# A change to a kernel

A Trainium2 kernel in raw Bass for eight cores. Each change is traced through the code before it is run; then its result is given, and at the end why.

## The inputs

From the reference program:

~~~python
kernel_name = 'mk_adj_seq_d4_adj_r2_3fea8d'
~~~

The reference program's inputs, by name, type and shape, before any split over the cores:

~~~text
x: float32 [8, 1024, 256]
adj: int32 [8, 1024, 1024]
L0_gnn_ln1_g: float32 [256]
L0_gnn_ln1_b: float32 [256]
L0_gnn_ln2_g: float32 [256]
L0_gnn_ln2_b: float32 [256]
L0_gnn_wq: float32 [256, 256]
L0_gnn_bq: float32 [256]
L0_gnn_wk: float32 [256, 256]
L0_gnn_bk: float32 [256]
L0_gnn_wv: float32 [256, 256]
L0_gnn_bv: float32 [256]
L0_gnn_wo: float32 [256, 256]
L0_gnn_bo: float32 [256]
L0_gnn_w1: float32 [256, 1024]
L0_gnn_b1: float32 [1024]
L0_gnn_w2: float32 [1024, 256]
L0_gnn_b2: float32 [256]
L1_gnn_W: float32 [512, 256]
L1_gnn_b: float32 [256]
L1_gnn_gamma: float32 [256]
L1_gnn_beta: float32 [256]
L2_gnn_Wq: float32 [256, 256]
L2_gnn_Wk: float32 [256, 256]
L2_gnn_Wv: float32 [256, 256]
L2_gnn_Wo: float32 [256, 256]
L2_gnn_bo: float32 [256]
L2_gnn_gamma: float32 [256]
L2_gnn_beta: float32 [256]
L3_gnn_Wq: float32 [2, 128, 256]
L3_gnn_bq: float32 [2, 128]
L3_gnn_Wk: float32 [2, 128, 256]
L3_gnn_bk: float32 [2, 128]
L3_gnn_Wc: float32 [2, 256, 256]
L3_gnn_ln_g: float32 [2, 256]
L3_gnn_ln_b: float32 [2, 256]
~~~

## The kernel

This version passes the check below. Parts that the changes do not touch are left out, as marked.

~~~python
import concourse.bass as bass
from concourse import mybir
from contextlib import ExitStack
F32 = mybir.dt.float32
F32R = mybir.dt.float32r
I32 = mybir.dt.int32
ALU = mybir.AluOpType
ACT = mybir.ActivationFunctionType
P = 128
D = 256
DC = D // P
BIG = 1.0e30
EPS = 1.0e-5
TURNED_BEFORE = 6
DV = D + 2
class Preload:
    def __init__(self, nc, ctx, N, w1, w2, w_fold, w_dir, gamma, beta, b1, b2):
        self.mask = ctx.enter_context(nc.sbuf_tensor("mask", [P, N // P, N], F32))
        flat = self.mask[:].rearrange("p t n -> p (t n)")
# ... lines 20 to 22 left out
        self.rows = (gamma, beta, b1, b2)
        self.count = 16 * (3 + len(w_fold) + len(self.rows))
        self.col = ctx.enter_context(nc.sbuf_tensor("mlp_col", [P, 2, DC], F32))
        self.b1_col = ctx.enter_context(nc.sbuf_tensor("mlp_b1_col", [P, b1.shape[0] // P], F32))
        self.b2_row = ctx.enter_context(nc.sbuf_tensor("mlp_b2_row", [P, D], F32))
# ... lines 28 to 33 left out
    def load(self, sp):
# ... lines 35 to 37 left out
        gamma, beta, b1, b2 = self.rows
        for dst, src in ((self.col[:, 0, :], gamma), (self.col[:, 1, :], beta), (self.b1_col[:], b1)):
# ... lines 40 to 43 left out
class FirstNorm:
    def __init__(self, nc, ctx, x, z, tiles):
        def sb(name, shape):
            return ctx.enter_context(nc.sbuf_tensor(f"first_{name}", shape, F32))
        self.x, self.z, self.tiles = x, z, tiles
        self.stats, self.mean_var, self.c = sb("stats", [P, tiles, 6]), sb("mean_var", [P, tiles, 2]), sb("c", [P, 4, tiles])
        self.stats_part, self.stats_done, self.c_part, self.c_done, self.z_done = (
            nc.alloc_semaphore(name=f"first_{n}") for n in ("stats_part", "stats_done", "c_part", "c_done", "z_done"))
# ... lines 52 to 71 left out
class AttentionWeights:
    def __init__(self, nc, ctx, tag, wq, wk, wv, wo, bq, bk, bo, gamma, beta, score_scale, preload=None):
        def sb(name, shape, dt=F32):
            return ctx.enter_context(nc.sbuf_tensor(f"{tag}_{name}", shape, dt))
        self.folded = wo is not None
        self.sources, self.bq, self.bk, self.bo, self.gamma, self.beta = [wq, wk, wv] + [wo] * self.folded, bq, bk, bo, gamma, beta
        self.score_scale = score_scale
        self.preload = preload
        self.raw = preload.w_fold if preload else [sb(f"w_raw{i}", [P, DC, w.shape[1]]) for i, w in enumerate(self.sources)]
        QW = D if self.folded else P
        self.wq, self.wv = ([sb(f"{n}_{part}", [P, DC, w], F32R) for part in ("hi", "lo")] for n, w in (("wq", QW), ("wv", D)))
# ... lines 83 to 86 left out
        else:
            self.wk = [sb(f"wk_{part}", [P, DC, P], F32R) for part in ("hi", "lo")]
# ... lines 89 to 92 left out
        self.loads = (0 if preload else len(self.sources)) + 2 + (1 if self.folded else 2)
    def sync(self, sp):
        for raw, w in [] if self.preload else zip(self.raw, self.sources):
            sp.dma_start(raw[:], w.rearrange("(c p) n -> p c n", p=P)).then_inc(self.w_in, 16)
        sp.dma_start(self.gamma_row[:], self.gamma.partition_broadcast(P)).then_inc(self.w_in, 16)
        sp.dma_start(self.beta_row[:], self.beta.partition_broadcast(P)).then_inc(self.w_in, 16)
# ... lines 99 to 103 left out
    def tensor(self, pe, banks):
        pe.wait_ge(self.preload.loaded, self.preload.count)
# ... lines 106 to 112 left out
    def vector(self, dve, piece, banks=None):
# ... lines 114 to 119 left out
                                      self.score_scale if j == 0 else 1.0, None, ALU.mult).then_inc(self.w_part, 1)
            else:
                dve.tensor_scalar(self.raw[0][:], self.raw[0][:], self.score_scale, None, ALU.mult).then_inc(self.w_part, 1)
                dve.tensor_scalar(self.bqk[:, 0:1], self.bqk[:, 0:1], self.score_scale, None, ALU.mult).then_inc(self.w_part, 1)
        else:
            pairs = ([(self.w_fold[0], self.wq), (self.w_fold[1], self.wv)] if self.folded else
                     [(self.raw[0], self.wq), (self.raw[1], self.wk), (self.raw[2], self.wv)])
            full, (hi, lo) = pairs[piece - 1]
            dve.wait_ge(self.w_part, 2 * piece)
# ... lines 129 to 135 stand in the diff
    RING = 3
    QC = [DC if w.folded else 1 for w in weights]
    order = []
    for w, qc in zip(weights, QC):
# ... lines 140 to 146 stand in the diff
        return base[l] + max([i + 1 for i, f in enumerate(order[l]) if f[:len(kind)] == kind], default=0)
    def normed_by(g):
        return g // T * (T - 1) + min(g % T + 1, T - 1)
    with nc.cleanup_on_exit(), ExitStack() as ctx:
        def sb(name, shape, dt=F32):
            return ctx.enter_context(nc.sbuf_tensor(f"att_{name}", shape, dt))
        def pb(name, shape):
            return ctx.enter_context(nc.psum_tensor(f"att_{name}", shape, F32))
        def sem(name):
# ... lines 156 to 165 stand in the diff
        row_max = [sb(f"row_max{j}", [P, 1]) for j in range(2)]
        has_key = [sb(f"has_key{j}", [P, 1]) for j in range(2)]
        inv = sb("inv", [P, 2])
        y = [sb(f"y{j}", [P, D]) for j in range(2)]
        stats, mean_var = sb("stats", [P, 6]), [sb(f"mean_var{j}", [P, 2]) for j in range(2)]
        ln_c = [sb(f"ln_c{j}", [P, 4]) for j in range(2)]
        ps_s = [pb(f"ps_s{j}", [P, N]) for j in range(2)]
        ps_t = pb("ps_t", [P, N])
        ps_o = pb("ps_o", [P, HALF])
        ps_p = pb("ps_p", [P, HALF])
        ring = [ps_p[:], ps_t[:, 0:HALF], ps_t[:, HALF:2 * HALF]]
        names = ("proj_full proj_hi proj_lo ones_made score_full bias_used shifted turned exp_done prob_high prob_low_1 "
                 "prob_low_2 out_full out_read has_key_made inv_made stats_part stats_done rstd_part rstd_done normed new_part "
                 "new_done res_biased last_part last_done")
        (proj_full, proj_hi, proj_lo, ones_made, score_full, bias_used, shifted, turned, exp_done, prob_high, prob_low_1,
         prob_low_2, out_full, out_read, has_key_made, inv_made, stats_part, stats_done, rstd_part, rstd_done, normed, new_part,
         new_done, res_biased, last_part, last_done) = (sem(n) for n in names.split())
        block = ctx.enter_context(nc.Block())
        xs = [x_in, x_other]
        G = L * T
        @block.sync
        def _(sp):
            for w in weights[1:]:
                w.sync(sp)
            out_t = out[0].rearrange("(t p) d -> t p d", p=P)
            for t in range(T):
# ... lines 192 to 195 left out
                sp.dma_start(out_t[t], xs[L % 2][:, t, :]).then_inc(stored, 16)
            sp.wait_ge(stored, 16 * T)
        @block.gpsimd
        def _(pool):
            def p_low(g):
                pool.wait_ge(prob_high, 2 * g + 2)
                for k in (2, 3):
                    part = slice(k * T // 4, (k + 1) * T // 4)
                    pool.tensor_tensor(prob_lo[g % 2][:, part, :], prob[g % 2][:, part, :],
                                       prob_hi[g % 2][:, part, :].bitcast(F32), ALU.subtract).then_inc(prob_low_2, 1)
# ... lines 206 to 219 left out
            def affine(g):
                l, t = divmod(g, T)
                w, new = weights[l], xs[(l + 1) % 2][:, t, :]
# ... lines 223 to 226 left out
            for l, w in enumerate(weights):
                if w.folded:
                    pool.wait_ge(proj_full, place(l, ("X",)))
# ... lines 230 to 239 left out
        def _(act):
            def high(l, i):
                kind, n, w = order[l][i], base[l] + i, weights[l]
                act.wait_ge(proj_full, n + 1)
                ps = ring[n % RING]
                j, bias = kind[1], 0.0
                s = slice(j * HALF, (j + 1) * HALF)
                if kind[0] == "X":
                    dst, src = xT_hi[:, :, 2 * j * P:(2 * j + 2) * P], ps.rearrange("p (c n) -> p c n", c=DC)
                elif kind[0] == "Q":
                    dst, src, bias = qT_hi[:, kind[2], s], ps, 0.0 if w.folded else w.bqk[:, 0:1]
                elif kind[0] == "K":
                    dst, src, bias = kT[l][0][:, 0, s], ps, w.bqk[:, 1:2]
                else:
                    dst, src = v_hi[:, 2 * j:2 * j + 2, 0:D], ps.rearrange("p (t n) -> p t n", n=D)
                act.activation(dst, src, ACT.Identity, bias=bias).then_inc(proj_hi, 1)
            def exps(g):
                for h in range(2):
                    half = slice(h * T // 2, (h + 1) * T // 2)
# ... lines 259 to 261 left out
                    act.activation(prob[g % 2][:, half, :], ps_t[:, h * HALF:(h + 1) * HALF].rearrange("p (t n) -> p t n", n=P),
                                   ACT.Exp).then_inc(exp_done, 1)
                for h in range(2):
                    half = slice(h * T // 2, (h + 1) * T // 2)
# ... lines 266 to 272 left out
            for l in range(L):
                for i in range(EARLY if l else 0, len(order[l])):
                    high(l, i)
                exps(l * T)
                end = (l + 1) * T
                for g in range(l * T, end):
# ... lines 279 to 282 left out
                    if g >= end - EARLY and l + 1 < L:
                        high(l + 1, g - end + EARLY)
        @block.tensor
        def _(pe):
            def three(out, l_hi, l_lo, r_hi, r_lo, n, last):
                pe.matmul(out, l_hi, r_hi, start=(n == 0), stop=False)
                pe.matmul(out, l_hi, r_lo, start=False, stop=False)
                return pe.matmul(out, l_lo, r_hi, start=False, stop=(n == last))
            def fill(l, i):
                kind, n, w, j = order[l][i], base[l] + i, weights[l], order[l][i][1]
                ps = ring[n % RING]
                if n >= RING:
                    pe.wait_ge(proj_lo, n - RING + 1)
# ... lines 296 to 307 left out
                elif kind[0] == "V":
                    if 2 * j >= TURNED_BEFORE or l > 0:
                        pe.wait_ge(proj_lo, place(l, ("X", j)))
                    for r in range(2):
                        ts = slice((2 * j + r) * P, (2 * j + r + 1) * P)
# ... lines 313 to 315 left out
                else:
                    if not w.folded:
                        pe.wait_ge(w.w_part, w.steps)
                    if 4 * j + 2 >= TURNED_BEFORE or l > 0:
                        pe.wait_ge(proj_lo, place(l, ("X", 2 * j + 1)))
                    matrix = w.wq if kind[0] == "Q" else w.wk
                    ws = slice(kind[2] * P, (kind[2] + 1) * P)
                    for c in range(DC):
                        mm = three(ps, matrix[0][:, c, ws], matrix[1][:, c, ws], xT_hi[:, c, s], xT_lo[:, c, s], c, DC - 1)
                mm.then_inc(proj_full, 1)
            def scores(g):
                l, t = divmod(g, T)
                if t == 0:
                    pe.wait_ge(proj_lo, max(place(l, kind) for kind in (("X",), ("K",), ("Q", 0))))
# ... lines 330 to 338 left out
            def turn(g):
                if g % T == 0:
                    pe.wait_ge(proj_lo, base[g // T + 1])
# ... lines 342 to 361 left out
            for l in range(L):
                first, end = l * T, (l + 1) * T
                for i in range(EARLY if l else 0, len(order[l]) - 1):
                    fill(l, i)
                scores(first)
                fill(l, len(order[l]) - 1)
# ... lines 368 to 378 left out
        def _(dve):
            dve.memset(v_hi[:, :, D:D + 1].bitcast(F32), 1.0).then_inc(ones_made, 1)
            dve.memset(v_hi[:, :, D + 1:DV].bitcast(F32), 0.0).then_inc(ones_made, 1)
            dve.memset(v_lo[:, :, D:DV].bitcast(F32), 0.0).then_inc(ones_made, 1)
            inverses = 0
            def low(l, i):
                kind, n, w = order[l][i], base[l] + i, weights[l]
                dve.wait_ge(proj_hi, n + 1)
                ps = ring[n % RING]
                j, bias = kind[1], None
                s = slice(j * HALF, (j + 1) * HALF)
                if kind[0] == "X":
                    s = slice(2 * j * P, (2 * j + 2) * P)
                    dst, src, hi = xT_lo[:, :, s], ps.rearrange("p (c n) -> p c n", c=DC), xT_hi[:, :, s]
                elif kind[0] == "Q":
                    dst, src, hi = qT_lo[:, kind[2], s], ps, qT_hi[:, kind[2], s]
                    bias = None if w.folded else w.bqk[:, 0:1]
                elif kind[0] == "K":
                    dst, src, hi, bias = kT[l][1][:, 0, s], ps, kT[l][0][:, 0, s], w.bqk[:, 1:2]
                else:
                    s = slice(2 * j, 2 * j + 2)
                    dst, src, hi = v_lo[:, s, 0:D], ps.rearrange("p (t n) -> p t n", n=D), v_hi[:, s, 0:D]
                if bias is None:
                    dve.tensor_tensor(dst, src, hi.bitcast(F32), ALU.subtract).then_inc(proj_lo, 1)
                else:
                    dve.scalar_tensor_tensor(dst, src, bias, hi.bitcast(F32), ALU.add, ALU.subtract).then_inc(proj_lo, 1)
            def shift(g):
# ... lines 406 to 408 left out
                dve.tensor_tensor_reduce(score[g % 2][:], ps_s[g % 2][:], mask[:, g % T, :], 1.0, -3.0e38, ALU.add, ALU.max,
# ... lines 410 to 413 left out
            def p_low(g):
                half = slice(0, T // 2)
# ... lines 416 to 418 left out
            def finish(g):
# ... lines 420 to 426 left out
                if weights[l].folded:
# ... lines 428 to 442 left out
            def norm_last(l):
                g = (l + 1) * T - 1
                w, row, new = weights[l], y[g % 2], xs[(l + 1) % 2][:, T - 1, :]
# ... lines 446 to 448 left out
                if l + 1 < L:
                    low(l + 1, EARLY)
# ... lines 451 to 453 left out
            for l in range(L):
                first, end = l * T, (l + 1) * T
                for i in range(EARLY + 1 if l else 0, len(order[l]) - 1):
                    low(l, i)
                shift(first)
                low(l, len(order[l]) - 1)
                shift(first + 1)
                p_low(first)
                for g in range(first, end):
                    if g + 2 < end:
                        shift(g + 2)
                    if g == end - 1 and l + 1 < L:
                        low(l + 1, 1)
# ... lines 467 to 474 left out
                    if g == end - 2 and l + 1 < L:
                        low(l + 1, 0)
                    if l == 0 and g < weights[1].pieces:
                        for w in weights[1:]:
                            w.vector(dve, g)
TINY = 1.0e-13
EARLY_MASKS = 6
def make_mask(dve, mask, t):
# ... lines 483 to 489 stand in the diff
    RING = 4
    HALF = 512
    NEXT = TURNED_BEFORE // 2
    with nc.cleanup_on_exit(), ExitStack() as ctx:
        def sb(name, shape, dt=F32):
            return ctx.enter_context(nc.sbuf_tensor(f"{tag}_{name}", shape, dt))
        def pb(name, shape):
            return ctx.enter_context(nc.psum_tensor(f"{tag}_{name}", shape, F32))
        def sem(name):
            return nc.alloc_semaphore(name=f"{tag}_{name}")
        w_hi, w_lo = w_parts
# ... lines 501 to 507 stand in the diff
        kind1 = [sb(f"kind1_{j}", [P, T, P], F32R) for j in range(2)]
        kind2 = [sb(f"kind2_{j}", [P, T, P], F32R) for j in range(2)]
        cnt, inv = sb("cnt", [P, 2, 1]), sb("inv", [P, 2, 1])
        mean1, mean12, y = sb("mean1", [P, D]), sb("mean12", [P, D]), sb("y", [P, D])
        stats, mean_var, ln_c = sb("stats", [P, 6]), sb("mean_var", [P, 2]), sb("ln_c", [P, 4])
        ring = [pb(f"ring{i}", [P, HALF]) for i in range(RING)]
        ps_o = [pb(f"ps_o{i}", [P, 2, HALF]) for i in range(2)]
        names = ("rows_in kind_const_made ones_made proj_full proj_hi proj_lo kind1_made kind2_part kind2_made out_full out_read "
                 "fin_part stats_done rstd_part rstd_done normed new_part new_done mask_made")
        (rows_in, kind_const_made, ones_made, proj_full, proj_hi, proj_lo, kind1_made, kind2_part, kind2_made, out_full, out_read,
         fin_part, stats_done, rstd_part, rstd_done, normed, new_part, new_done, mask_made) = (sem(n) for n in names.split())
        adj_in = [sem(f"adj_in{j}") for j in range(2)]
        mask_in = sem("mask_in")
        adj_t = adj[0].rearrange("(t p) m -> p t m", p=P)
        block = ctx.enter_context(nc.Block())
        def parts_of(n):
# ... lines 524 to 529 stand in the diff
        @block.sync
        def _(sp):
            for dst, src in ((bias_row, bias), (gamma_row, gamma), (beta_row, beta)):
                sp.dma_start(dst[:], src.partition_broadcast(P)).then_inc(rows_in, 16)
            def load_adj(t):
                sp.dma_start(adj_sb[t % 2][:], adjT[0, t]).then_inc(adj_in[t % 2], 16)
            load_adj(0)
            load_adj(1)
            sp.dma_start(mask[:, EARLY_MASKS:T, :].bitcast(I32), adj_t[:, EARLY_MASKS:T, :]).then_inc(mask_in, 16)
# ... lines 539 to 543 left out
        def _(pool):
            pool.wait_ge(rows_in, 16 * 3)
            for t in range(T):
# ... lines 547 to 554 left out
                if t < T - 1:
                    pool.wait_ge(normed, t + 1)
                    pool.tensor_tensor(x_new[:, t, :], x_new[:, t, :], gamma_row[:], ALU.mult).then_inc(new_part, 1)
                    pool.wait_ge(new_part, t + 1)
                    pool.tensor_tensor(x_new[:, t, :], x_new[:, t, :], beta_row[:], ALU.add).then_inc(new_done, 1)
        @block.scalar
        def _(act):
            def high(n):
                ps, hi, _ = parts_of(n)
                act.wait_ge(proj_full, n + 1)
                act.activation(hi, ps, ACT.Identity).then_inc(proj_hi, 1)
# ... lines 566 to 573 left out
            def normalise(t):
                act.wait_ge(rstd_done, t + 1)
                act.activation(x_new[:, t, :], y[:], ACT.Identity, bias=ln_c[:, 2:3], scale=ln_c[:, 1:2]).then_inc(normed, 1)
            act.wait_ge(kind_const_made, 2)
            for n in range(NP):
                if n in KINDS_AT:
                    make_kind2(KINDS_AT.index(n))
                high(n)
            for t in range(T - 2):
                make_kind2(t + 2)
                normalise(t)
# ... lines 585 to 591 stand in the diff
                pe.matmul(out, l_hi, r_hi, start=(n == 0), stop=False)
                pe.matmul(out, l_hi, r_lo, start=False, stop=False)
                return pe.matmul(out, l_lo, r_hi, start=False, stop=(n == last))
            def turn(n, src, i):
                for c in range(DC):
                    for j in range(2):
                        mm = pe.transpose(ring[n % RING][:, (2 * c + j) * P:(2 * c + j + 1) * P],
                                          src[:, 2 * i + j, c * P:(c + 1) * P], ident[:])
                mm.then_inc(proj_full, 1)
            def turn_next(i):
# ... lines 602 to 607 stand in the diff
                if t >= 2:
                    pe.wait_ge(out_read, t - 1)
                for d, kind in ((0, kind1), (1, kind2)):
                    if d == 1:
                        pe.wait_ge(kind2_made, t + 1)
                    for k in range(T):
                        if t == 0 and d == 0:
                            pe.wait_ge(proj_lo, XB + k + 1)
                        pe.matmul(ps_o[j][:, d, 0:DV], kind[j][:, k, :], y_hi[:, k, d, :], start=(k == 0), stop=False)
                        mm = pe.matmul(ps_o[j][:, d, 0:DV], kind[j][:, k, :], y_lo[:, k, d, :], start=False, stop=(k == T - 1))
                mm.then_inc(out_full, 1)
            pe.wait_ge(ones_made, 3)
            for n in range(NP):
                if n >= RING:
                    pe.wait_ge(proj_lo, n - RING + 1)
                if n < XB:
                    turn(n, x_tok, n)
                else:
                    pe.wait_ge(proj_lo, (n - XB) // 2 + 1)
                    s = slice((n - XB) * P, (n - XB + 1) * P)
                    for c in range(DC):
                        mm = three(ring[n % RING][:].rearrange("p (j n) -> p j n", j=2), xT_hi[:, c, s], xT_lo[:, c, s],
                                   w_hi[:, :, c, :], w_lo[:, :, c, :], c, DC - 1)
                    mm.then_inc(proj_full, 1)
            for t in range(T - 1):
                aggregate(t)
            for i in range(NEXT - 1):
# ... lines 635 to 640 stand in the diff
            dve.memset(kind_const[:, 1:2], 1.0).then_inc(kind_const_made, 1)
            dve.memset(y_hi[:, :, :, D:D + 1].bitcast(F32), 1.0).then_inc(ones_made, 1)
            dve.memset(y_hi[:, :, :, D + 1:DV].bitcast(F32), 0.0).then_inc(ones_made, 1)
            dve.memset(y_lo[:, :, :, D:DV].bitcast(F32), 0.0).then_inc(ones_made, 1)
            def low(n):
                ps, hi, lo = parts_of(n)
                dve.wait_ge(proj_hi, n + 1)
                dve.tensor_tensor(lo, ps, hi.bitcast(F32), ALU.subtract).then_inc(proj_lo, 1)
            def make_kind1(t):
# ... lines 650 to 654 left out
            def finish(t):
# ... lines 656 to 667 left out
                dve.scalar_tensor_tensor(y[:], mean12[:], 0.0, x_tok[:, t, :], ALU.max, ALU.add).then_inc(out_read, 1)
# ... lines 669 to 672 left out
            for n in range(NP):
                if n in KINDS_AT:
                    make_kind1(KINDS_AT.index(n))
                low(n)
                if n in MASKS_AT:
                    dve.wait_ge(mask_in, 16)
                    make_mask(dve, mask, EARLY_MASKS + MASKS_AT.index(n)).then_inc(mask_made, 1)
            dve.wait_ge(rows_in, 16 * 3)
            for t in range(T):
                if t + 2 < T:
                    make_kind1(t + 2)
                if t == T - 1:
                    for i in range(NEXT - 1):
                        low(NP + i)
                finish(t)
            dve.wait_ge(stats_done, T)
            dve.scalar_tensor_tensor(y[:], y[:], mean_var[:, 0:1], gamma_row[:], ALU.subtract, ALU.mult).then_inc(fin_part, 1)
            low(NP + NEXT - 1)
# ... lines 691 to 696 stand in the diff
EARLY_TILES = 2
EDGE = 0.1
Q_PARTS, K_PARTS = (0, 0, 1), (0, 1, 0)
PARTS = len(Q_PARTS)
class HeadsBias:
    def __init__(self, nc, ctx, tag, adj, N):
        def sb(name, shape, dt=F32):
            return ctx.enter_context(nc.sbuf_tensor(f"{tag}_{name}", shape, dt))
        self.N = N
        self.adj_t = adj[0].rearrange("(t p) m -> t p m", p=P)
        self.edges = [sb(f"edges{j}", [P, N]) for j in range(2)]
        self.bias = [sb(f"bias{j}", [P, N]) for j in range(2)]
        self.adj_in = [nc.alloc_semaphore(name=f"{tag}_adj_in{j}") for j in range(2)]
        self.mask_made, self.edge_made, self.bias_made = (
            nc.alloc_semaphore(name=f"{tag}_{n}") for n in ("mask_made", "edge_made", "bias_made"))
# ... lines 712 to 716 left out
    def make_edges(self, act, g, part):
# ... lines 718 to 720 left out
        half = slice(part * self.N // 2, (part + 1) * self.N // 2)
# ... lines 722 to 726 left out
def stack_chunk(sp, stack, parts, order, landed, c, cols):
    heads = slice(c * GROUP, (c + 1) * GROUP)
    for j, part in enumerate(order):
        sp.dma_start(stack[:].bitcast(F32)[j::PARTS, heads, cols], parts[part].bitcast(F32)[:, c, cols]).then_inc(landed, 16)
def heads_project(nc, tag, consts, x_in, x_tok, qT, kT, q_stack, k_stack, qk_in, v, bias, g1, b1, wq, bq, wk, bk, wv, bv, N):
    T = N // P
    HALF = 512
    RING = 7
    SCALE = -float(HD) ** -0.5
    HT = T // 2
    XQ = 4
    SEQ = [("X", 0), ("X", 1), ("K", 0, 0), ("X", 2), ("X", 3), ("K", 0, 1), ("K", 1, 0), ("K", 1, 1), ("Q", 0, 0), ("Q", 1, 0),
           ("V", 0), ("V", 1), ("V", 2), ("V", 3), ("Q", 0, 1), ("Q", 1, 1)]
    AT = {tile: n for n, tile in enumerate(SEQ)}
    with nc.cleanup_on_exit(), ExitStack() as ctx:
        def sb(name, shape, dt=F32):
            return ctx.enter_context(nc.sbuf_tensor(f"{tag}_{name}", shape, dt))
        def sem(name):
            return nc.alloc_semaphore(name=f"{tag}_{name}")
# ... lines 746 to 756 left out
        ident, small = consts
# ... lines 758 to 760 left out
        ring = [ctx.enter_context(nc.psum_tensor(f"{tag}_ring{i}", [P, HALF], F32)) for i in range(RING)]
        ps_c = ctx.enter_context(nc.psum_tensor(f"{tag}_ps_c", [P, HALF], F32))
        names = ("vec_in bv_in ready vec_turned col_made gain_made wide_made shift_qk shift_v by_dim_made sum_made ordered qk_bias_made v_bias_made "
                 "w_scaled w_high w_split full high low stat_part stats_done rstd_part rstd_done z_done_a z_done_d")
        (vec_in, bv_in, ready, vec_turned, col_made, gain_made, wide_made, shift_qk, shift_v, by_dim_made, sum_made, ordered, qk_bias_made, v_bias_made,
         w_scaled, w_high, w_split, full, high, low, stat_part, stats_done, rstd_part, rstd_done, z_done_a, z_done_d) = (sem(n) for n in names.split())
        x_loaded = [sem(f"x_loaded{j}") for j in range(XQ)]
        w_in = [sem(f"w_in{i}") for i in range(3)]
        x_t = x_in[0].rearrange("(t p) d -> p t d", p=P)
        block = ctx.enter_context(nc.Block())
# ... lines 771 to 775 left out
        def _(sp):
            for j in range(XQ):
                part = slice(j * T // XQ, (j + 1) * T // XQ)
                sp.dma_start(x_tok[:, part, :], x_t[:, part, :]).then_inc(x_loaded[j], 16)
                if j == XQ // 2 - 1:
                    sp.dma_start(w_raw[1][:], wk.rearrange("(c p) n -> p c n", p=P)).then_inc(w_in[1], 16)
            for i, w in ((0, wq), (2, wv)):
# ... lines 783 to 786 left out
            for c in range(DC):
                sp.wait_ge(low, AT["K", c, 1] + 1)
                stack_chunk(sp, k_stack, kT, K_PARTS, qk_in[c], c, slice(0, N))
                sp.wait_ge(low, max(AT["K", c, 1], AT["Q", c, 0]) + 1)
                stack_chunk(sp, q_stack, qT, Q_PARTS, qk_in[c], c, slice(0, EARLY_TILES * P))
        @block.gpsimd
        def _(pool):
# ... lines 794 to 799 left out
            for j in range(2):
                half = slice(j * HT, (j + 1) * HT)
# ... lines 802 to 812 left out
        def _(act):
            for i, vector in enumerate((g1, b1, bq, bk)):
                act.dma_start(vec_rows[:, i, :], vector.rearrange("(c p) -> c p", p=P)).then_inc(vec_in, 16)
            def normalise(j):
                act.wait_ge(rstd_done, j + 1)
                for t in range(j * HT, j * HT + HT // 2):
                    act.activation(z[:, t, :], x_tok[:, t, :], ACT.Identity, bias=ln_c[:, 2, t:t + 1],
                                   scale=ln_c[:, 1, t:t + 1]).then_inc(z_done_a, 1)
            normalise(0)
            for n, tile in enumerate(SEQ):
                if tile == ("K", 0, 0):
                    normalise(1)
                if tile[0] == "V":
                    continue
                act.wait_ge(full, n + 1)
                if tile[0] == "X":
                    ts = slice(2 * tile[1] * P, (2 * tile[1] + 2) * P)
                    act.activation(zT_hi[:, :, ts], ring[n % RING][:].rearrange("p (c n) -> p c n", c=DC), ACT.Identity).then_inc(high, 1)
                else:
                    kind, m, k = tile
                    if k == 0 and m == 0:
                        act.wait_ge(qk_bias_made, 1 if kind == "K" else 2)
                    s = slice(k * HALF, (k + 1) * HALF)
                    act.activation((qT, kT)[kind == "K"][0][:, m, s], ring[n % RING][:], ACT.Identity,
                                   bias=qk_bias[:, int(kind == "K"), m:m + 1]).then_inc(high, 1)
                if tile == ("Q", 1, 0):
# ... lines 839 to 841 left out
        def _(pe):
            def three(out, l_hi, l_lo, r_hi, r_lo, n, last):
                pe.matmul(out, l_hi, r_hi, start=(n == 0), stop=False)
                pe.matmul(out, l_hi, r_lo, start=False, stop=False)
                return pe.matmul(out, l_lo, r_hi, start=False, stop=(n == last))
# ... lines 847 to 868 left out
            for n, tile in enumerate(SEQ):
                kind = tile[0]
                ps = ring[n % RING]
                if n >= RING:
                    pe.wait_ge(low, n - RING + 1)
# ... lines 874 to 879 left out
                elif kind == "V":
# ... lines 881 to 887 left out
                    for r in range(2):
                        t = 2 * tile[1] + r
                        ts = slice(t * P, (t + 1) * P)
# ... lines 891 to 893 left out
                else:
# ... lines 895 to 900 left out
                    pe.wait_ge(low, AT["X", 2 * k + 1] + 1)
                    ws, ts = slice(m * P, (m + 1) * P), slice(k * HALF, (k + 1) * HALF)
# ... lines 903 to 907 left out
                if tile == ("X", 3):
# ... lines 909 to 913 left out
        def _(dve):
            def statistics(j):
                tiles = range(j * HT, (j + 1) * HT)
                for t in tiles:
                    if t * XQ % T == 0:
                        dve.wait_ge(x_loaded[t * XQ // T], 16)
                    dve.bn_stats(stats[:, t, :], x_tok[:, t, :]).then_inc(stat_part, 1)
# ... lines 921 to 955 left out
            for n, tile in enumerate(SEQ):
# ... lines 957 to 972 left out
                if tile == ("V", 0):
# ... lines 974 to 977 left out
                if tile[0] == "V":
                    dve.wait_ge(full, n + 1)
                else:
                    dve.wait_ge(high, n + 1 - sum(done[0] == "V" for done in SEQ[:n]))
                if tile[0] == "X":
                    ts = slice(2 * tile[1] * P, (2 * tile[1] + 2) * P)
                    dve.tensor_tensor(zT_lo[:, :, ts], ring[n % RING][:].rearrange("p (c n) -> p c n", c=DC),
                                      zT_hi[:, :, ts].bitcast(F32), ALU.subtract).then_inc(low, 1)
                elif tile[0] == "V":
                    k = tile[1]
                    dve.tensor_tensor(v[:, 2 * k:2 * k + 2, :, :], ring[n % RING][:].rearrange("p (t h d) -> p t h d", t=2, h=H),
                                      v_bias[:].rearrange("p (h d) -> p h d", h=H).unsqueeze(1).to_broadcast([P, 2, H, HD]),
                                      ALU.add).then_inc(low, 1)
                else:
                    kind, m, k = tile
                    s = slice(k * HALF, (k + 1) * HALF)
                    hi, lo = (qT, kT)[kind == "K"]
                    if m == 0 and k == 0:
                        dve.wait_ge(qk_bias_made, 1 if kind == "K" else 2)
                    dve.scalar_tensor_tensor(lo[:, m, s], ring[n % RING][:], qk_bias[:, int(kind == "K"), m:m + 1],
                                             hi[:, m, s].bitcast(F32), ALU.add, ALU.subtract).then_inc(low, 1)
                if tile == ("Q", 1, 0):
                    bias.make_mask(dve, 0)
def heads_attend(nc, tag, consts, x_res, x_new, qT, kT, q_stack, k_stack, qk_in, v, bias, preload, first_norm, wo, bo, N):
    T = N // P
    HALF = 512
# ... lines 1004 to 1006 left out
    with nc.cleanup_on_exit(), ExitStack() as ctx:
        def sb(name, shape, dt=F32):
            return ctx.enter_context(nc.sbuf_tensor(f"{tag}_{name}", shape, dt))
        def pb(name, shape):
            return ctx.enter_context(nc.psum_tensor(f"{tag}_{name}", shape, F32))
        def sem(name):
            return nc.alloc_semaphore(name=f"{tag}_{name}")
# ... lines 1014 to 1105 left out
        def _(pe):
            def three(out, l_hi, l_lo, r_hi, r_lo, n, last):
                pe.matmul(out, l_hi, r_hi, start=(n == 0), stop=False)
                pe.matmul(out, l_hi, r_lo, start=False, stop=False)
                return pe.matmul(out, l_lo, r_hi, start=False, stop=(n == last))
# ... lines 1111 to 1122 left out
            def wait_free(*use):
# ... lines 1124 to 1126 left out
                last = slots[i - len(ps_t)]
                if last[0] == "turn":
                    pe.wait_ge((evac_a, evac_d)[last[2]], last[1] + 1)
                elif last[0] == "raw":
                    pe.wait_ge(att_done, last[1] + 1)
                elif last[0] == "att":
                    pe.wait_ge(attT_low, last[1] + 1)
                else:
                    pe.wait_ge(x_done, last[1] + 1)
# ... lines 1136 to 1197 left out
        def _(dve):
# ... lines 1199 to 1222 left out
            def add_residual(g):
                dve.wait_ge(wo_full, g + 1)
                dve.wait_ge(res_ready, 1)
                dve.tensor_tensor(x_new[:, g, :], bank("out", g)[:, 0:D], x_res[:, g, :], ALU.add).then_inc(x_done, 1)
# ... lines 1227 to 1254 left out
def mlp_layer(nc, tag, consts, x_tok, x_out, preload, following, w_dir_parts, adj, N):
    HALF = 512
    CT = HALF // P
    NC = N // HALF
    with nc.cleanup_on_exit(), ExitStack() as ctx:
        def sb(name, shape, dt=F32):
            return ctx.enter_context(nc.sbuf_tensor(f"{tag}_{name}", shape, dt))
        def pb(name, shape):
            return ctx.enter_context(nc.psum_tensor(f"{tag}_{name}", shape, F32))
        def sem(name):
            return nc.alloc_semaphore(name=f"{tag}_{name}")
# ... lines 1266 to 1269 left out
        x_c, x_new = ([x[:, c * CT:(c + 1) * CT, :] for c in range(NC)] for x in (x_tok, x_out))
# ... lines 1271 to 1289 left out
        def _(sp):
            following.sync(sp)
            for i, (split, count) in enumerate(((w1_split, 2), (w2_split, 1), (following.w_ps, 2))):
                sp.wait_ge(split, count)
                sp.dma_start(preload.mask[:, 2 * i:2 * i + 2, :].bitcast(I32), adj_t[:, 2 * i:2 * i + 2, :]).then_inc(mask_in[i], 16)
# ... lines 1295 to 1316 left out
        def _(act):
# ... lines 1318 to 1322 left out
            act.wait_ge(preload.loaded, preload.count)
# ... lines 1324 to 1344 left out
        def _(pe):
            def three(out, l_hi, l_lo, r_hi, r_lo, n, last):
                pe.matmul(out, l_hi, r_hi, start=(n == 0), stop=False)
                pe.matmul(out, l_hi, r_lo, start=False, stop=False)
                return pe.matmul(out, l_lo, r_hi, start=False, stop=(n == last))
            def turn(c):
                src = z if c else x_new[0]
# ... lines 1352 to 1358 left out
            following.tensor(pe, ps_f)
            for c in range(NC):
                pe.wait_ge(zT_low, DC * (c + 1))
                for f in range(FT):
# ... lines 1363 to 1367 left out
                    s = slice(f * P, (f + 1) * P)
                    for d in range(DC):
                        mm = three(ps_h[f % 2][:], w1_hi[:, d, s], w1_lo[:, d, s], zT_hi[:, d, :], zT_lo[:, d, :], d, DC - 1)
# ... lines 1371 to 1373 left out
                for t in range(CT):
# ... lines 1375 to 1379 left out
                    s = slice(t * P, (t + 1) * P)
                    for f in range(FT):
                        if t == 0:
                            pe.wait_ge(h_low, FT * c + f + 1)
                        mm = three(ps_o[t % 2][:, 0:D], h_hi[:, f, s], h_lo[:, f, s], w2_hi[:, f, :], w2_lo[:, f, :], f, FT - 1)
                    mm.then_inc(out_full, 1)
        @block.vector
        def _(dve):
# ... lines 1388 to 1401 left out
            dve.wait_ge(preload.loaded, preload.count)
# ... lines 1403 to 1407 left out
            for c in range(NC):
                last = c == NC - 1
                for f in range(FT):
                    if not last and f in (2, 3):
                        for t in range((f - 2) * CT // 2, (f - 1) * CT // 2):
                            dve.bn_stats(stats[:, t, :], x_c[c + 1][:, t, :]).then_inc(stat_part, 1)
                    if not last and f == 4:
# ... lines 1415 to 1426 left out
                for t in range(CT):
                    if t == 1 and not last:
                        split_low(c + 1)
                    dve.wait_ge(out_full, CT * c + t + 1)
                    dve.tensor_tensor(x_new[c][:, t, :], ps_o[t % 2][:, 0:D], x_c[c][:, t, :], ALU.add).then_inc(x_done, 1)
                    if c == 0 and t == 1:
                        following.vector(dve, 0, ps_f)
                    if c == 0 and t == 2:
                        following.vector(dve, 1)
                    if c == 0 and t == 3:
                        following.vector(dve, 2)
                    if last and t == 0:
                        dve.tensor_copy(w_dir_parts[0][:], preload.w_dir).then_inc(w_part, 1)
                    if last and t == 1:
                        dve.wait_ge(w_part, 1)
                        dve.tensor_tensor(w_dir_parts[1][:], preload.w_dir, w_dir_parts[0][:].bitcast(F32), ALU.subtract).then_inc(w_part, 1)
                    if last and 2 * t < EARLY_MASKS:
                        dve.wait_ge(mask_in[t], 16)
                        for m in (2 * t, 2 * t + 1):
                            make_mask(dve, preload.mask, m).then_inc(mask_made, 1)
def graph_net(nc, x, adj, adj_turned, ln1_g, ln1_b, ln2_g, ln2_b, wq0, bq0, wk0, bk0, wv0, bv0, wo0, bo0, w1, b1, w2, b2,
              w_dir, b_dir, gamma1, beta1, wq2, wk2, wv2, wo2, bo2, gamma2, beta2, wq3, bq3, wk3, bk3, wc3, gamma3, beta3,
              out):
    B, N, _ = x.shape
    out_stored = nc.alloc_semaphore(name="out_stored")
    T = N // P
    L, _, F = wq3.shape
    with ExitStack() as tokens:
        x_a, x_b = (tokens.enter_context(nc.sbuf_tensor(f"x_{n}", [P, T, D], F32)) for n in "ab")
        consts = [tokens.enter_context(nc.sbuf_tensor(n, [P, w], F32)) for n, w in (("ident", P), ("small", 3))]
        preload = Preload(nc, tokens, N, w1, w2, (wq2, wk2, wv2, wo2), w_dir, ln2_g, ln2_b, b1, b2)
        with ExitStack() as heads:
            qT, kT = (preload.parts(i, N) for i in range(2))
            q_stack = heads.enter_context(nc.sbuf_tensor("q_stack", [PARTS * HD, H, N], F32R))
            k_stack = heads.enter_context(nc.sbuf_tensor("k_stack", [PARTS * HD, H, N], F32R))
            v = heads.enter_context(nc.sbuf_tensor("v_heads", [P, T, H, HD], F32))
            qk_in = [nc.alloc_semaphore(name=f"qk_in{c}") for c in range(DC + 1)]
            bias = HeadsBias(nc, heads, "bias", adj, N)
            first_norm = FirstNorm(nc, heads, x_b, x_a, T // 2)
            heads_project(nc, "proj", consts, x, x_a, qT, kT, q_stack, k_stack, qk_in, v, bias, ln1_g, ln1_b, wq0, bq0, wk0, bk0, wv0, bv0, N)
            heads_attend(nc, "heads", consts, x_a, x_b, qT, kT, q_stack, k_stack, qk_in, v, bias, preload, first_norm, wo0, bo0, N)
# ... lines 1468 to 1478 stand in the diff
            "L2_gnn_Wq", "L2_gnn_Wk", "L2_gnn_Wv", "L2_gnn_Wo", "L2_gnn_bo", "L2_gnn_gamma", "L2_gnn_beta",
            "L3_gnn_Wq", "L3_gnn_bq", "L3_gnn_Wk", "L3_gnn_bk", "L3_gnn_Wc", "L3_gnn_ln_g", "L3_gnn_ln_b"]
def build_program(nc, shapes):
    args = []
    for name, (shape, dtype) in shapes.items():
        args.append(nc.dram_tensor(name, list(shape), dtype, kind="ExternalInput").ap())
    args.append(nc.dram_tensor("out", list(shapes["x"][0]), F32, kind="ExternalOutput").ap())
    graph_net(nc, *args)
def kernel(**inputs):
# ... lines 1488 to 1490 left out
    x, adj = np.asarray(inputs["x"]), np.asarray(inputs["adj"])
    B, N, _ = adj.shape
    adj_turned = adj.reshape(B, N // 128, 128, N // 128, 128).transpose(0, 1, 4, 3, 2)
# ... lines 1494 to 1499 left out
    cores = [{"x": np.ascontiguousarray(x[b:b + 1]), "adj": np.ascontiguousarray(adj[b:b + 1]),
              "adj_turned": np.ascontiguousarray(adj_turned[b:b + 1]), **shared} for b in range(B)]
# ... lines 1502 to 1505 left out
~~~

## The check

Each version is built for the chip and then run in the instruction-level simulator with its race detector on. The run must end, and the outputs must be finite and agree with the reference within bounds. A version can fail by a data race, a semaphore race, a deadlock, NaN or inf, wrong values, a read of memory that it has not written, or a refusal by the build. The simulator fills memory that was never written with NaN and refuses most reads of bytes that still belong to an earlier tile.

## Change 1, to the kernel above

~~~diff
--- before.py
+++ after.py
@@ -129,7 +129,7 @@
             dve.tensor_copy(hi[:], full[:]).then_inc(self.w_part, 1)
             dve.wait_ge(self.w_part, 2 * piece + 1)
             dve.tensor_tensor(lo[:], full[:], hi[:].bitcast(F32), ALU.subtract).then_inc(self.w_part, 1)
-def attention_layers(nc, consts, x_in, x_other, out, stored, mask, xT, weights, N):
+def attention_layers(nc, consts, x_in, x_other, out, stored, mask, xT, qT, v, weights, N):
     T = N // P
     HALF = 512
     L = len(weights)
@@ -140,7 +140,7 @@
         q0, q1 = ([("Q", h, m) for m in range(qc)] for h in range(2))
         k0, k1 = ([("K", h, 0)] * (not w.folded) for h in range(2))
         order.append([("X", 0), ("X", 1), ("X", 2)] + q0 + k0 + [("V", 0), ("V", 1), ("X", 3), ("V", 2)] + k1 + q1 + [("V", 3)])
-    order[0] = order[0][TURNED_BEFORE // 2:]
+    order[0] = [f for f in order[0] if f not in PROJECTED_BEFORE and f not in [("X", i) for i in range(TURNED_BEFORE // 2)]]
     base = [sum(len(o) for o in order[:l]) for l in range(L + 1)]
     EARLY = 2
     def place(l, kind):
@@ -156,10 +156,10 @@
             return nc.alloc_semaphore(name=f"att_{name}")
         ident, small = consts
         xT_hi, xT_lo = xT
-        qT_hi, qT_lo = sb("qT_hi", [P, DC, N], F32R), sb("qT_lo", [P, DC, N], F32R)
+        qT_hi, qT_lo = qT
         k_own = [sb(f"kT_{part}", [P, 1, N], F32R) for part in ("hi", "lo")]
         kT = [(xT_hi, xT_lo) if w.folded else k_own for w in weights]
-        v_hi, v_lo = sb("v_hi", [P, T, DV], F32R), sb("v_lo", [P, T, DV], F32R)
+        v_hi, v_lo = v
         score = [sb(f"score{j}", [P, N]) for j in range(2)]
         prob = [sb(f"prob{j}", [P, T, P]) for j in range(2)]
         prob_hi, prob_lo = ([sb(f"prob_{part}{j}", [P, T, P], F32R) for j in range(2)] for part in ("hi", "lo"))
@@ -483,7 +483,8 @@
     return dve.tensor_scalar(mask[:, t, :], mask[:, t, :].bitcast(I32), 0.0, -BIG, ALU.is_equal, ALU.mult)
 KINDS_AT = (7, 9)
 MASKS_AT = (8, 10)
-def direction_layer(nc, tag, consts, nextT, x_tok, x_new, adj, mask, adjT, w_parts, bias, gamma, beta, N):
+PROJECTED_BEFORE = [("Q", 0, 0), ("Q", 0, 1), ("V", 0)]
+def direction_layer(nc, tag, consts, nextT, nextQ, nextV, following, x_tok, x_new, adj, mask, adjT, w_parts, bias, gamma, beta, N):
     T = N // P
     XB, YB = T // 2, T
     NP = XB + YB
@@ -501,7 +502,7 @@
         bias_row, gamma_row, beta_row = sb("bias_row", [P, D]), sb("gamma_row", [P, D]), sb("beta_row", [P, D])
         ident, small = consts
         kind_const = sb("kind_const", [P, 2])
-        xT_hi, xT_lo = sb("xT_hi", [P, DC, N], F32R), sb("xT_lo", [P, DC, N], F32R)
+        xT_hi, xT_lo = nextQ
         y_hi, y_lo = sb("y_hi", [P, T, 2, DV], F32R), sb("y_lo", [P, T, 2, DV], F32R)
         adj_sb = [sb(f"adj_sb{j}", [P, T, P], I32) for j in range(2)]
         off = [sb(f"off{j}", [P, T, P]) for j in range(2)]
@@ -524,6 +525,11 @@
             ps = ring[n % RING][:]
             if XB <= n < NP:
                 return ps.rearrange("p (j n) -> p j n", j=2), y_hi[:, n - XB, :, 0:D], y_lo[:, n - XB, :, 0:D]
+            if n >= NP + NEXT:
+                kind, j = PROJECTED_BEFORE[n - NP - NEXT][0], PROJECTED_BEFORE[n - NP - NEXT][-1]
+                if kind == "Q":
+                    return ps, nextQ[0][:, j, 0:HALF], nextQ[1][:, j, 0:HALF]
+                return ps.rearrange("p (t n) -> p t n", n=D), nextV[0][:, 2 * j:2 * j + 2, 0:D], nextV[1][:, 2 * j:2 * j + 2, 0:D]
             (hi, lo), i = ((xT_hi, xT_lo), n) if n < XB else (nextT, n - NP)
             s = slice(2 * i * P, (2 * i + 2) * P)
             return ps.rearrange("p (c n) -> p c n", c=DC), hi[:, :, s], lo[:, :, s]
@@ -585,7 +591,8 @@
             for i in range(NEXT - 1):
                 high(NP + i)
             normalise(T - 2)
-            high(NP + NEXT - 1)
+            for n in range(NP + NEXT - 1, NP + NEXT + len(PROJECTED_BEFORE)):
+                high(n)
         @block.tensor
         def _(pe):
             def three(out, l_hi, l_lo, r_hi, r_lo, n, last):
@@ -602,6 +609,21 @@
                 pe.wait_ge(proj_lo, NP + i - RING + 1)
                 pe.wait_ge(new_done, 2 * i + 2)
                 turn(NP + i, x_new, i)
+            def project_next(n):
+                kind, j = PROJECTED_BEFORE[n - NP - NEXT][0], PROJECTED_BEFORE[n - NP - NEXT][-1]
+                pe.wait_ge(proj_lo, max(n - RING + 1, NP + 2))
+                (hi, lo), ps = nextT, ring[n % RING]
+                if kind == "Q":
+                    ws = slice(j * P, (j + 1) * P)
+                    for c in range(DC):
+                        mm = three(ps[:], following.wq[0][:, c, ws], following.wq[1][:, c, ws], hi[:, c, 0:HALF], lo[:, c, 0:HALF], c, DC - 1)
+                else:
+                    for r in range(2):
+                        ts = slice((2 * j + r) * P, (2 * j + r + 1) * P)
+                        for c in range(DC):
+                            mm = three(ps[:, r * D:(r + 1) * D], hi[:, c, ts], lo[:, c, ts], following.wv[0][:, c, :], following.wv[1][:, c, :],
+                                       c, DC - 1)
+                mm.then_inc(proj_full, 1)
             def aggregate(t):
                 j = t % 2
                 pe.wait_ge(kind1_made, t + 1)
@@ -635,6 +657,8 @@
                 turn_next(i)
             aggregate(T - 1)
             turn_next(NEXT - 1)
+            for n in range(NP + NEXT, NP + NEXT + len(PROJECTED_BEFORE)):
+                project_next(n)
         @block.vector
         def _(dve):
             dve.memset(kind_const[:, 0:1], -2.0).then_inc(kind_const_made, 1)
@@ -691,6 +715,8 @@
             dve.wait_ge(fin_part, 5 * T + 1)
             dve.wait_ge(rstd_part, 3 * T - 1)
             dve.scalar_tensor_tensor(x_new[:, T - 1, :], y[:], ln_c[:, 1:2], beta_row[:], ALU.mult, ALU.add).then_inc(new_done, 1)
+            for n in range(NP + NEXT, NP + NEXT + len(PROJECTED_BEFORE)):
+                low(n)
 H = 8
 HD = D // H
 GROUP = P // HD
@@ -1468,11 +1494,12 @@
         fold = AttentionWeights(nc, tokens, "fold_w", wq2, wk2, wv2, wo2, None, None, bo2, gamma2, beta2, float(D) ** -0.5, preload)
         w_dir_parts = [tokens.enter_context(nc.sbuf_tensor(f"w_dir_{part}", [P, 2, DC, D], F32R)) for part in ("hi", "lo")]
         mlp_layer(nc, "mlp", consts, x_b, x_a, preload, fold, w_dir_parts, adj, N)
-        xT = [tokens.enter_context(nc.sbuf_tensor(f"xT_{part}", [P, DC, N], F32R)) for part in ("hi", "lo")]
-        direction_layer(nc, "dir", consts, xT, x_a, x_b, adj, preload.mask, adj_turned, w_dir_parts, b_dir, gamma1, beta1, N)
+        xT, qT = ([tokens.enter_context(nc.sbuf_tensor(f"{n}T_{part}", [P, DC, N], F32R)) for part in ("hi", "lo")] for n in "xq")
+        v = [tokens.enter_context(nc.sbuf_tensor(f"v_{part}", [P, T, DV], F32R)) for part in ("hi", "lo")]
+        direction_layer(nc, "dir", consts, xT, qT, v, fold, x_a, x_b, adj, preload.mask, adj_turned, w_dir_parts, b_dir, gamma1, beta1, N)
         last = [AttentionWeights(nc, tokens, f"att{k}_w", wq3[k], wk3[k], wc3[k], None, bq3[k], bk3[k], None, gamma3[k],
                                  beta3[k], float(F) ** -0.5) for k in range(L)]
-        attention_layers(nc, consts, x_b, x_a, out, out_stored, preload.mask, xT, [fold] + last, N)
+        attention_layers(nc, consts, x_b, x_a, out, out_stored, preload.mask, xT, qT, v, [fold] + last, N)
 _WEIGHTS = ["L0_gnn_ln1_g", "L0_gnn_ln1_b", "L0_gnn_ln2_g", "L0_gnn_ln2_b",
             "L0_gnn_wq", "L0_gnn_bq", "L0_gnn_wk", "L0_gnn_bk", "L0_gnn_wv", "L0_gnn_bv", "L0_gnn_wo", "L0_gnn_bo",
             "L0_gnn_w1", "L0_gnn_b1", "L0_gnn_w2", "L0_gnn_b2", "L1_gnn_W", "L1_gnn_b", "L1_gnn_gamma", "L1_gnn_beta",
~~~

### Trace

1. Hunks in order.
 - `attention_layers` gains `qT, v` parameters.
 - `order[0]` now drops the X tiles 0 to 2 and everything in `PROJECTED_BEFORE`.
 - Its own `qT_*` and `v_*` allocations become the passed tensors.
 - `PROJECTED_BEFORE` and the new `direction_layer` signature appear.
 - The layer's `xT_hi, xT_lo` become `nextQ`.
 - `parts_of` gains the case `n >= NP + NEXT`.
 - The ACT tail runs `high` for more n.
 - PE gains `project_next`, called after the last `turn_next`.
 - DVE gains `low` after the last `x_new` write.
 - `graph_net` allocates `xT, qT, v` in `tokens` and passes them with `fold`.

2. Constants. `T*P = N`; the masks, `KINDS_AT` up to 9 and `MASKS_AT` up to 10 fit N = 1024 and T = 8. Then XB = 4, YB = 8, NP = 12, NEXT = 3. New indices are n = 15, 16, 17, for ("Q",0,0), ("Q",0,1) and ("V",0).

3. Index meaning. In attention a Q tuple is (kind, half, chunk): `qT_hi[:, kind[2], s]` with s from `kind[1]`. The new code takes `[-1]`, the chunk for Q, and writes `nextQ[0][:, j, 0:HALF]`, which is half 0. For ("V",0), `[-1]` is 0, and the destination `2 * j:2 * j + 2, 0:D` matches attention's. Q uses `following.wq[..][:, c, ws]` against tokens 0 to 511. V uses tokens 0 to 255 against `wv`. Attention adds no bias for a folded Q or for V, and `high` here adds none either. The values agree.

4. Operand legality. Weights, `nextT`, `nextQ` and `nextV` are all F32R. The Q output is 512 fp32 columns, exactly one bank. V writes two 256-column groups in one bank. The second group's start clears written-bits over that bank, but the first group is already complete. The Trainium skill's PSUM page says only bits are cleared, not data, so the first 256 columns stand. `low` reads one PSUM tensor and one SBUF tensor, which VectorE may do. Shapes are [P,512] for Q and [P,2,256] for V on both sides.

5. Are the weights written? `fold.vector` pieces 0, 1 and 2 run inside `mlp_layer`, and `pairs[piece - 1]` gives piece 1 to `wq` and piece 2 to `wv`. The tensors live in `tokens` under `fold`. The direction layer follows that block, so the names and bytes match.

6. Are the X inputs ready? `pe.wait_ge(proj_lo, max(n - RING + 1, NP + 2))` gives 14 for n = 15, 14 for 16 and 14 for 17. DVE issues `low` in ascending n, so 14 covers n = 12 and 13, which are X tiles 0 and 1, tokens 0 to 511. Each `low` waited on `proj_hi`, so the hi half is covered too.

7. Ring reuse. n = 15 uses ring[3], last used by n = 11, which needs proj_lo 12. n = 16 uses ring[0], last used by n = 12, which needs 13. n = 17 uses ring[1], last used by n = 13, which needs 14. All are met by 14. n = 14 holds ring[2], which none of the new tiles touch. Eight banks in total (four of ring, two pairs of `ps_o`) are unchanged. No bank conflict arises.

8. Does aliasing `xT_hi` with `nextQ` destroy a live operand? The Y projections n = 4 to 11 read `xT_hi` and `xT_lo`. ACT writes the new tiles into `nextQ[0]` only in `high(15)` and `high(16)`, the first after `act.wait_ge(proj_full, 16)` and the second after it. PE's sixteenth increment follows those matmuls, and the skill's TensorE page states that MATMULs complete in program order. DVE's earlier reads of hi in `low(0..3)` are behind PE's wait for proj_lo 14. The DVE overwrite of `nextQ[1]` waits for proj_hi 16, which is later still. The new matmuls read `nextT`, not the aliased tensor. Closed.

9. Deadlock. The PE tail is aggregate(7), turn_next(2), then n = 15 to 17. Its new waits need proj_lo 14, which DVE supplies with `low(NP + i)` for i = 0, 1 before `finish(T - 1)`. Those need `high(12)` and `high(13)`, issued by ACT ahead of `normalise(T - 2)`, and `turn_next(0)` and `turn_next(1)`, issued by PE before aggregate(7). ACT's range is 14 to 17, with waits proj_full 15 to 18; PE makes exactly 18. DVE's new lows wait proj_hi 16 to 18; ACT makes 18. None of the printed waits makes PE's new work depend on `low(14)` or on anything DVE does after it. The order is acyclic.

10. DVE neighbours: the last `x_new` write precedes `low(15)`, which touches ring[3], `nextQ[1]` and `nextQ[0]` only. No operand is shared.

11. Attention order by hand. Layer 0 is folded, so there is no K. After filtering: V1, X3, V2, Q(1,0), Q(1,1), V3, six entries, where it was nine. `place(0, ("X",))` is 2; `place(0, ("Q", 0))` finds nothing and gives 0 through `default=0`; the same holds for ("K",). `scores(0)` waits proj_lo 2, and Q half 0 is already in `qT`. Q half 1 waits for `place(l, ("X", 3))` = 2. V3 likewise. V1 and V2 have 2*j = 2 and 4, below 6, and read X tiles turned before.

12. Could the shorter order shift which ring slot the early tiles of layer 1 use? `base[1]` was 9 and is now 6; both are 0 modulo 3. Layer 1's tile 0 therefore still goes to ps_p and tile 1 to `ps_t`'s first half. Since later bases shift by the same 3, every later slot is unchanged. In layer 0: n = 0, 1, 2 take fresh slots, n = 3 waits proj_lo 1, n = 4 waits 2, n = 5 waits 3. DVE runs lows 0 to 4 before `shift(0)`, and `fill` of n = 5 follows `scores(0)`, which needs only 2. The first `turn` waits `base[1]` = 6, every low. No stall.

13. Other uses: `pool.wait_ge(proj_full, place(l, ("X",)))` now waits 2, where X3 completes. The lines after it are left out, but X3 is the only layer-0 turn of tokens left. `v` columns D and D+1 are still set by attention's memsets, disjoint from 0:D written earlier. Lines 330 to 338 and 342 to 361, with the remaining waits, are left out; the printed uses compute counts through `place` and `base`.

14. Space. `qT` replaces the layer's own `xT` at equal size. The growth in the direction layer is `v`: 2 × 8 × 258 × 4 = 16512 bytes. The printed large buffers there are mask 32 KiB, x 16, xT and qT 32, v about 16, y about 32, adjacency, off and kinds 32, w_dir 8, and fold weights and rows around 15: roughly 190 KiB against about 208 usable. Attention's own total does not change, because its buffers only moved into `tokens`. New names `qT_hi` and `v_hi` do not clash with `v_heads` or the prefixed names.

15. Forecast: no fault follows from the printed lines. The riskiest access is `high(15)` overwriting the bytes that served as this layer's transposed input; `act.wait_ge(proj_full, n + 1)` closes it. The remaining doubt lies in left-out waits of attention and in unprinted buffers. The version should pass.

Verdict before the run: it passes the check (chance of passing: 89 in 100).

### Result

The version passed the check. It also gave the right result on a Trainium2 chip.

## Why change 1 passed

A near version failed with a data race:

~~~text
PsumBankConflict: PSUM bank conflict (core 0): Activation READ(att_ps_t) and the earlier PE WRITE(att_ps_t) both use PSUM bank 5, partitions 0-31, and nothing orders them: the earlier instruction is PE instruction #2424 and engine Activation is only synchronized with PE instructions through #2420.
Prior Instruction I-5616 :  PE Matmult out=[dt.float32@att_ps_t_set+896:[[1024, 128], [1, 128]]] in=[dt.float32@ident_set:[[128, 128], [1, 128]], dt.float32@x_a_set+384:[[2048, 128], [1, 128]]] start_tensor_calc=True stop_tensor_calc=True is_transpose=True tile_size=(128, 128) tile_position=(0, 0)  update:S[att_proj_full]++1
[cut]
~~~

From that version to this one:

~~~diff
--- before.py
+++ after.py
@@ -484,5 +484,5 @@
 KINDS_AT = (7, 9)
 MASKS_AT = (8, 10)
-PROJECTED_BEFORE = [("Q", 0, 0), ("Q", 0, 1), ("V", 0), ("V", 1)]
+PROJECTED_BEFORE = [("Q", 0, 0), ("Q", 0, 1), ("V", 0)]
 def direction_layer(nc, tag, consts, nextT, nextQ, nextV, following, x_tok, x_new, adj, mask, adjT, w_parts, bias, gamma, beta, N):
     T = N // P
~~~

The easiest place to break is the attention ring, not the new projections. `ring = [ps_p[:], ps_t[:, 0:HALF], ps_t[:, HALF:2 * HALF]]` puts slots 1 and 2 in the two `ps_t` halves that `exps` reads, so the slot of layer 1's early tiles matters. With three names in `PROJECTED_BEFORE`, `order[0]` has six entries and `base[1]` is 6, so layer 1's X0 uses 6 % 3 = 0, `ps_p`. The kernel before had 9, the same slot.

The near version adds ("V", 1). Five entries remain, `base[1]` is 5, and X0 goes to slot 2, the second half of `ps_t`. The message fits: column 896 is 512 + 384, the fourth 128-column block, and `x_a_set+384` is token tile 1, chunk 1, so the write is X0's last transpose. X0's four transposes end at #2424, while Activation is synchronised only through #2420. The message does not name the Activation read. Of the printed Activation reads of `ps_t`, `high` waits for `proj_full` of its own tile, which leaves `exps`; the group is not shown, and the last one is likely.

For this kernel the rule is that, with no wait added, filtering tiles from `order[0]` must leave `base[1]` a multiple of the printed `RING = 3`, so that X0 stays in `ps_p`. X1, the second early tile, then takes `ps_t[:, 0:HALF]`, as in the kernel before; ACT's printed loop handles it one group later, at `g = end - 1`. The PSUM skill page and the message agree that two engines with nothing to order them on one bank and quadrant can collide. The near version's chip run: not run.

The trace in hindsight. The forecast was right. Step 12 decided it: "both are 0 modulo 3" recounts as 9 and 6, and it puts layer 1's first tile in `ps_p`. It also placed tile 1 in `ps_t`'s first half, but did not say that `exps` reads `ps_t`, which is why tile 0's slot matters.

Step 14 is false in its sum: "roughly 190 KiB" should be about 183 KiB for the buffers it lists, since 32 + 16 + 32 + 16.1 + 32.25 + 32 + 8 + 15 is 183.4.

Step 15 named `high(15)` as the riskiest access; the near version broke at step 12's slot instead.

Steps 13 and 14 rested partly on left-out lines: the remaining attention waits and the unprinted buffers. The pass settles both doubts for the checker, and the correct chip output was also reported.

To carry over. When tiles are removed from a numbered sequence whose ring slots partly overlap a buffer with another use, recompute each later base modulo the ring size. Check that each tile issued early still lands in a slot outside that buffer, or in one whose other use is over by then.
